# A change to a kernel

A Trainium2 kernel in raw Bass. Each change is traced through the code before it is run; then its result is given, and at the end why.

## The inputs

The reference program's inputs, by name, type and shape:

~~~text
x: float32 [16, 128, 256]
ctx_2048: float32 [16, 128, 256]
g_xattn: float32 [2]
g_ffn: float32 [2]
L0_xattn_Wq: float32 [256, 256]
L0_xattn_bq: float32 [256]
L0_xattn_Wkv: float32 [256, 512]
L0_xattn_bkv: float32 [512]
L0_xattn_Wp: float32 [256, 256]
L0_xattn_bp: float32 [256]
L0_ffn_w_norm: float32 [256]
L0_ffn_w_router: float32 [256, 32]
L0_ffn_w_gate: float32 [32, 256, 176]
L0_ffn_w_up: float32 [32, 256, 176]
L0_ffn_w_down: float32 [32, 176, 256]
L0_ffn_sw_gate: float32 [256, 704]
L0_ffn_sw_up: float32 [256, 704]
L0_ffn_sw_down: float32 [704, 256]
L0_ffn_w_shared_gate: float32 [256, 1]
L1_xattn_time_decay: float32 [256]
L1_xattn_time_first: float32 [256]
L1_ffn_gate_w: float32 [256, 8]
L1_ffn_w_gate: float32 [8, 256, 176]
L1_ffn_w_up: float32 [8, 256, 176]
L1_ffn_w_down: float32 [8, 176, 256]
L1_ffn_sw_gate: float32 [256, 352]
L1_ffn_sw_up: float32 [256, 352]
L1_ffn_sw_down: float32 [352, 256]
~~~

## The kernel

This version passes the check below. Parts that the changes do not touch are left out, as marked.

~~~python
from contextlib import ExitStack
import numpy as np
import concourse.bass as bass
from concourse import mybir
ALU = mybir.AluOpType
ACT = mybir.ActivationFunctionType
AX = mybir.AxisListType
F32 = mybir.dt.float32
BF16 = mybir.dt.bfloat16
F16 = mybir.dt.float16
U8 = mybir.dt.uint8
U16 = mybir.dt.uint16
# ... lines 13 to 19 left out
def program(nc, a, out, stop=None):
    x, ctx_in = a["x"], a["ctx_2048"]
    B, T, C = x.shape
# ... lines 23 to 35 left out
    G = 4
    NG = NT // G
# ... lines 38 to 47 left out
    with ExitStack() as whole:
# ... lines 49 to 53 left out
        bank = whole.enter_context(nc.psum_tensor("bank", [P, 8, 512], F32))
# ... lines 55 to 87 left out
        late_sems = ("turned_outputs", "outputs_copied", "projections", "projections_added", "group_statistics", "deviations",
                     "rows_normalised", "offsets_ready", "turned_rows", "rows_copied", "router_products", "logits_copied", "exponents_ready",
                     "router_exponentials", "choices_marked", "places_counted", "places_taken", "destinations_ready", "residuals_ready",
                     "slots_numbered", "slots_marked", "table_products", "rows_chosen", "gate_products", "gates_passed", "up_products", "hidden_ready", "shared_answers", "shared_answers_added",
                     "vector_steps", "scale_logs", "groups_combined")
        sm_ = {n: sem("f0_" + n) for n in late_sems}
# ... lines 94 to 112 left out
        before, every = sb("before", [P, P], BF16), sb("every", [P, P], BF16)
# ... lines 114 to 959 left out
        with ExitStack() as ffn:
# ... lines 961 to 1007 left out
            def shared_answers_tensor(pe, i, g, k0=0, k1=G):
# ... lines 1009 to 1011 left out
                for k in range(k0, k1):
                    n = i * G + k
                    if n >= 2:
                        pe.wait_ge(sm_["shared_answers_added"], n - 1)
# ... lines 1016 to 1033 left out
            def shared_answers_vector(ve, i, g, k0=0, k1=G):
                for k in range(k0, k1):
# ... lines 1036 to 1038 left out
                    ve.scalar_tensor_tensor(x_sb[:, t, :], bank[:, 6 + k % 2, 0:C], sgate[:, t:t + 1], x_sb[:, t, :],
                                            ALU.mult, ALU.add).then_inc(sm_["shared_answers_added"], 1)
# ... lines 1041 to 1303 left out
            with ExitStack() as experts:
# ... lines 1305 to 1332 left out
                def experts_tensor(pe):
# ... lines 1334 to 1363 left out
                    pe.wait_ge(sm_["shared_answers_added"], G)
# ... lines 1365 to 1433 left out
                def experts_pool(po):
# ... lines 1435 to 1437 left out
                    for e in range(AHEAD):
                        if e == 4:
                            po.wait_ge(sm_["hidden_ready"], NW0)
                        if e == 8:
                            po.wait_ge(sm_["shared_answers_added"], 2)
# ... lines 1443 to 1459 left out
            with ExitStack() as mixing:
# ... lines 1461 to 1481 left out
                with ExitStack() as keys:
# ... lines 1483 to 1565 left out
                    def second_answers_tensor(pe, g, k, at):
                        pe.wait_ge(sm_["hidden_ready"], NG * NW0 + NW1 * (g + 1))
                        for c, w in enumerate(WID1):
                            mm = pe.matmul(at, second_hidden_rows(g, c)[0:w, k * P:(k + 1) * P], v1d[0:w, c, :], start=c == 0, stop=c == NW1 - 1)
                        mm.then_inc(sm_["shared_answers"], 1)
                    def second_answers_vector(ve, g, k, at):
                        t = g * G + k
                        ve.wait_ge(mx_["rows_normalised"], g + 1)
                        ve.wait_ge(sm_["shared_answers"], (NG + g) * G + k + 1)
                        ve.scalar_tensor_tensor(x_sb[:, t, :], at, tgates[:, 3:4], x_sb[:, t, :], ALU.mult, ALU.add).then_inc(sm_["shared_answers_added"], 1)
                    def mixing_tensor(pe):
# ... lines 1577 to 1604 left out
                        def answers_taken(n):
                            pe.wait_ge(sm_["shared_answers_added"], n)
# ... lines 1607 to 1653 left out
                        shared_gate_tensor(pe, 2, 2, 3)
                        shared_up_tensor(pe, 2, 2, 2)
                        shared_gate_tensor(pe, 2, 2, 4)
                        turn_mixed(0)
                        shared_up_tensor(pe, 2, 2, 3)
                        shared_gate_tensor(pe, 2, 2, 5)
                        shared_up_tensor(pe, 2, 2, 4)
                        shared_gate_tensor(pe, 3, 3, 0)
                        shared_up_tensor(pe, 2, 2, 5)
                        shared_gate_tensor(pe, 3, 3, 1)
                        keys_taken(0)
                        turn_keys(1)
                        shared_answers_tensor(pe, 2, 2, 0, 1)
                        shared_answers_tensor(pe, 2, 2, 1, 2)
                        shared_answers_tensor(pe, 2, 2, 2, 3)
                        keys_taken(1)
                        turn_rows(0)
                        shared_answers_tensor(pe, 2, 2, 3, 4)
                        shared_up_tensor(pe, 3, 3, 0)
                        shared_gate_tensor(pe, 3, 3, 2)
                        shared_up_tensor(pe, 3, 3, 1)
                        shared_gate_tensor(pe, 3, 3, 3)
                        answers_taken(11)
                        router(0)
                        shared_up_tensor(pe, 3, 3, 2)
                        shared_gate_tensor(pe, 3, 3, 4)
                        shared_up_tensor(pe, 3, 3, 3)
                        rows_taken(0)
                        turn_keys(2)
                        mixed_taken(0)
                        turn_mixed(1)
                        shared_up_tensor(pe, 3, 3, 4)
                        shared_gate_tensor(pe, 3, 3, 5)
                        logits_taken(0)
                        places(0)
                        shared_up_tensor(pe, 3, 3, 5)
                        second_gate_tensor(pe, 0, 0)
                        places_taken(0)
                        shared_answers_tensor(pe, 3, 3, 0, 1)
                        shared_answers_tensor(pe, 3, 3, 1, 2)
                        shared_answers_tensor(pe, 3, 3, 2, 3)
                        second_gate_tensor(pe, 0, 1)
                        shared_answers_tensor(pe, 3, 3, 3, 4)
                        keys_taken(2)
                        turn_rows(1)
                        second_up_tensor(pe, 0, 0)
                        mixed_taken(1)
                        turn_mixed(2)
                        answers_taken(15)
                        router(1)
                        second_gate_tensor(pe, 0, 2)
                        second_up_tensor(pe, 0, 1)
                        rows_taken(1)
                        turn_keys(3)
                        second_up_tensor(pe, 0, 2)
                        logits_taken(1)
                        places(1)
                        second_gate_tensor(pe, 1, 0)
                        places_taken(1)
                        answers_taken(15)
                        second_answers_tensor(pe, 0, 0, bank[:, 6, 0:C])
                        second_gate_tensor(pe, 1, 1)
                        answers_taken(16)
                        second_answers_tensor(pe, 0, 1, bank[:, 7, 0:C])
                        answers_taken(17)
                        second_answers_tensor(pe, 0, 2, bank[:, 6, 0:C])
                        second_up_tensor(pe, 1, 0)
                        keys_taken(3)
                        turn_rows(2)
                        answers_taken(18)
                        second_answers_tensor(pe, 0, 3, bank[:, 7, 0:C])
                        second_gate_tensor(pe, 1, 2)
                        answers_taken(19)
                        router(2)
                        second_up_tensor(pe, 1, 1)
                        mixed_taken(2)
                        turn_mixed(3)
                        second_gate_tensor(pe, 2, 0)
                        logits_taken(2)
                        places(2)
# ... lines 1734 to 1746 stand in the diff
                        logits_taken(3)
                        places(3)
                        second_gate_tensor(pe, 2, 2)
                        second_up_tensor(pe, 2, 2)
# ... lines 1751 to 1765 stand in the diff
                        def count(name):
                            done[name] = done.get(name, 0) + 1
                            return done[name]
                        done = {}
                        def scales(g, name):
                            s = slice(g * G, (g + 1) * G)
                            ac.wait_ge(mx_[name + "_statistics"], g + 1)
                            ac.activation(std[:, s], mv[:, s, 1], ACT.Ln, bias=eps_ln[:], scale=1.0).then_inc(mx_["logs"], 1)
                            ac.wait_ge(mx_["logs"], count("logs"))
                            ac.activation(rstd[:, s], std[:, s], ACT.Exp, scale=-0.5).then_inc(mx_[name + "_scales"], 1)
                        def normalise(g, name, signal):
                            ac.wait_ge(mx_[name + "_offsets"], g + 1)
                            for t in tiles(g):
                                m = ac.activation(rows0[:, t, 0:C], x_sb[:, t, :], ACT.Identity, bias=nmr[:, t:t + 1], scale=rstd[:, t:t + 1])
                            m.then_inc(mx_[signal], 1)
                        def exponentials(g):
                            ac.wait_ge(mx_["keys_turned"], g + 1)
                            if g > 0:
                                ac.wait_ge(mx_["keys_summed"], g)
                            else:
                                ac.wait_ge(mx_["starts_ready"], 1)
                            if g >= 2:
                                ac.wait_ge(mx_["mixed_ready"], g - 1)
                            ac.activation(turns(ek[:])[:, :, 1:T], flat(4, 6).rearrange("p (s n) -> p s n", n=T)[:, :, 0:T - 1], ACT.Exp).then_inc(mx_["keys_raised"], 1)
                            for c in range(CK):
                                m = ac.activation(eu[:, g % 2, c, :], bank[:, 4 + c, :], ACT.Exp, bias=u_first[:, c:c + 1])
                            m.then_inc(mx_["exponentials"], 1)
                        def inverse(g):
                            ac.wait_ge(mx_["denominators"], g + 1)
                            if g >= 2:
                                ac.wait_ge(mx_["mixed_ready"], g - 1)
                            ac.activation(wide(inverses(g)), wide(eu[:, g % 2, :, :]), ACT.Ln).then_inc(mx_["denominator_logs"], 1)
                            ac.wait_ge(mx_["denominator_logs"], g + 1)
                            ac.activation(wide(inverses(g)), wide(inverses(g)), ACT.Exp, scale=-1.0).then_inc(mx_["inverses"], 1)
                        def copy_rows(g):
                            ac.wait_ge(mx_["rows_turned"], g + 1)
                            ac.copy(xT[:, :, g * 512:(g + 1) * 512], flat(4, 6).rearrange("p (c n) -> p c n", c=CK)).then_inc(mx_["rows_copied"], 1)
                        def copy_logits(g):
                            ac.wait_ge(mx_["router_products"], g + 1)
                            ac.copy(lg1[:, g * G:(g + 1) * G, :].rearrange("p k e -> p (k e)"), bank[:, 6, 0:G * E1]).then_inc(mx_["logits_copied"], 1)
                        def copy_places(g):
                            ac.wait_ge(mx_["places_counted"], g + 1)
                            if g >= 2:
                                ac.wait_ge(mx_["places_taken"], g - 1)
                            ac.copy(at1[:, g % 2, :], bank[:, 6, 0:G * E1]).then_inc(mx_["places_copied"], 1)
                        def router_exponentials(g):
                            s = slice(g * G, (g + 1) * G)
                            ac.wait_ge(mx_["exponents_ready"], g + 1)
                            ac.activation(ex1[:, s, :], ex1[:, s, :], ACT.Exp).then_inc(mx_["router_exponentials"], 1)
                        def silu1(g, c):
                            n, w = NG * NW0 + NW1 * g + c, WID1[c]
                            ac.wait_ge(sm_["gate_products"], n + 1)
                            ac.wait_ge(sm_["hidden_ready"], n - 1)
                            ac.activation(sil[0:w, n % 2, :], bank[0:w, 0, :], ACT.Silu).then_inc(sm_["gates_passed"], 1)
                        ac.wait_ge(mx_["decay_steps"], 2)
                        shared_scalar(ac, 1, 0, 1)
                        shared_scalar(ac, 1, 1, 2)
                        shared_scalar(ac, 1, 2, 3)
                        ac.wait_ge(s_got[0], 16 * G)
                        for c in range(CK):
                            m = ac.activation(fade[:, c, :], ctxT[:, c, 0:512], ACT.Identity, bias=decay[:, c:c + 1], scale=0.0)
                        m.then_inc(mx_["fades_spread"], 1)
                        shared_scalar(ac, 1, 3, 4)
                        shared_scalar(ac, 1, 4, 5)
                        shared_scalar(ac, 1, 5, 6)
                        shared_scalar(ac, 2, 0, 1)
                        ac.preload_act_table_set(LOGS)
                        scales(0, "first")
                        normalise(0, "first", "keys_normalised")
                        exponentials(0)
                        ac.preload_act_table_set(SILU)
                        shared_scalar(ac, 2, 1, 2)
                        ac.preload_act_table_set(LOGS)
                        inverse(0)
                        ac.preload_act_table_set(SILU)
                        shared_scalar(ac, 2, 2, 3)
                        shared_scalar(ac, 2, 3, 4)
                        shared_scalar(ac, 2, 4, 5)
                        ac.preload_act_table_set(LOGS)
                        scales(1, "first")
                        ac.preload_act_table_set(SILU)
                        shared_scalar(ac, 2, 5, 6)
# ... lines 1848 to 1926 left out
                    def mixing_vector(ve):
# ... lines 1928 to 1941 left out
                        def combine(g, answers):
                            ve.wait_ge(sm_["shared_answers_added"], answers)
# ... lines 1944 to 1951 left out
                        def first_statistics(g):
                            ve.wait_ge(sm_["groups_combined"], g + 1)
                            ve.wait_ge(sm_["shared_answers_added"], (g + 1) * G)
# ... lines 1955 to 2085 left out
                        def second_answers(g, k):
                            second_answers_vector(ve, g, k, bank[:, 6 + k % 2, 0:C])
# ... lines 2088 to 2097 left out
                        hidden0(1, 4)
                        first_statistics(0)
                        hidden0(1, 5)
                        offsets(0, "first")
                        combine(2, 4)
                        ve.wait_ge(sm_["groups_combined"], 2)
                        answers0(1, 0)
                        sum_keys(0)
                        denominators(0)
                        answers0(1, 1)
                        differences(0)
                        hidden0(2, 0)
                        answers0(1, 2)
                        answers0(1, 3)
                        hidden0(2, 1)
                        quotients(0)
                        hidden0(2, 2)
                        first_statistics(1)
                        hidden0(2, 3)
                        add_mixed(0)
                        offsets(1, "first")
                        hidden0(2, 4)
                        second_statistics(0)
                        hidden0(2, 5)
                        combine(3, 8)
                        ve.wait_ge(sm_["groups_combined"], 3)
                        answers0(2, 0)
                        offsets(0, "second")
                        sum_keys(1)
                        denominators(1)
                        answers0(2, 1)
                        differences(1)
                        hidden0(3, 0)
                        answers0(2, 2)
                        answers0(2, 3)
                        first_statistics(2)
                        hidden0(3, 1)
                        quotients(1)
                        offsets(2, "first")
                        hidden0(3, 2)
                        choose(0)
                        hidden0(3, 3)
                        add_mixed(1)
                        hidden0(3, 4)
                        sum_keys(2)
                        hidden0(3, 5)
                        second_statistics(1)
                        denominators(2)
                        ve.wait_ge(sm_["groups_combined"], 4)
                        answers0(3, 0)
                        differences(2)
                        offsets(1, "second")
                        answers0(3, 1)
                        answers0(3, 2)
                        quotients(2)
                        answers0(3, 3)
                        first_statistics(3)
                        second_hidden(0, 0)
                        place(0)
                        offsets(3, "first")
                        add_mixed(2)
                        second_statistics(2)
                        second_hidden(0, 1)
                        choose(1)
                        second_hidden(0, 2)
                        sum_keys(3)
                        second_answers(0, 0)
                        denominators(3)
                        offsets(2, "second")
                        place(1)
                        second_answers(0, 1)
                        differences(3)
                        second_answers(0, 2)
                        second_hidden(1, 0)
                        quotients(3)
                        choose(2)
                        second_hidden(1, 1)
                        add_mixed(3)
                        second_statistics(3)
                        second_hidden(1, 2)
# ... lines 2178 to 2195 stand in the diff
                    mixing_tensor(nc.tensor)
                    mixing_scalar(nc.scalar)
                    mixing_vector(nc.vector)
                with ExitStack() as experts1:
                    se = buffers(experts1)
                    erow1, erowT1 = se("erow1", [P, RING1, ROW1]), se("erowT1", [P, 2, CK, P])
                    esil1, eh1, ehT1 = se("esil1", [P, 2, F1]), se("eh1", [P, 2, F1]), se("ehT1", [FC, 2, 2, P])
                    yrow1 = se("yrow1", [P, YRING, C])
                    chosen1, summed1, target1 = se("chosen1", [P, 2, 2, K1]), se("summed1", [P, NB1, 2]), se("target1", [P, NB1], U32)
                    got_late = se("got_late", [P, 2 * G, K1 * C])
                    got_early = xT[:].rearrange("p c (t n) -> p (c t) n", n=K1 * C)
                    def got1(t):
                        return got_early[:, t, :] if t < 2 * G else got_late[:, t - 2 * G, :]
# ... lines 2209 to 2215 stand in the diff
                                sp.wait_ge(sx_["rows_turned"], E0 + b - RING1 + 1)
                                sp.wait_ge(sx_["payload_read"], E0 + b - RING1 + 1)
                            r = sp.value_load(row0_u[0:1, b:b + 1], min_val=0, max_val=ROWS1 - P)
                            sp.dma_start(erow1[:, b % RING1, :], dispatched1[ds(r, P), :]).then_inc(s_er1[b % RING1], 16)
                        sp.wait_ge(mx_["tables_ready"], 1)
                        sp.wait_ge(mx_["mixed_ready"], NG)
                        sp.wait_ge(mx_["mixed_turned"], NG)
                        sp.wait_ge(s_scatter1, 16 * NT * K1)
                        for b in range(NB1):
                            fetch_rows(b)
                        sp.wait_ge(sm_["hidden_ready"], NG * (NW0 + NW1))
                        for r in range(YRING):
                            sp.wait_ge(s_es[r], 16 * len(range(r, E0 + NB1, YRING)))
                        for t in range(NT):
                            sp.dma_start(got1(t), answered1[t * P * K1:(t + 1) * P * K1, :].rearrange("(p k) c -> p (k c)", k=K1)).then_inc(s_got[t // G], 16)
                        for i in range(2 * NG):
                            sp.wait_ge(sx_["halves_finished"], i + 1)
                            sp.dma_start(outr[:, 2 * i:2 * i + 2, :], x_sb[:, 2 * i:2 * i + 2, :]).then_inc(s_out, 16)
                        sp.wait_ge(s_out, 32 * NG)
                    def experts1_tensor(pe):
                        def turn_rows(b):
                            pe.wait_ge(s_er1[b % RING1], rows1_fetched(b))
                            if b >= 2:
                                pe.wait_ge(sx_["rows_scaled"], E0 + b - 1)
                            for c in range(CK):
                                mm = pe.transpose(bank[:, b % 2, c * P:(c + 1) * P], erow1[:, b % RING1, c * P:(c + 1) * P], ident[:])
                            mm.then_inc(sx_["rows_turned"], 1)
                        def load_owner(b):
                            expert[b] = pe.value_load(owner_u[0:1, b:b + 1], min_val=0, max_val=E1 - 1)
                        def hidden(b):
                            pe.wait_ge(sx_["rows_scaled"], E0 + b + 1)
                            if b >= 2:
                                pe.wait_ge(sx_["hidden"], E0 + b - 1)
                            for k in range(CK):
                                mm = pe.matmul(bank[:, 2 + b % 2, 0:2 * F1], erowT1[:, b % 2, k, :], w1gu[:, expert[b], k, :], start=k == 0, stop=k == CK - 1)
                            mm.then_inc(sx_["hidden_products"], 1)
                        def turn_hidden(b):
                            pe.wait_ge(sx_["hidden"], E0 + b + 1)
                            if b >= 2:
                                pe.wait_ge(sx_["hidden_copied"], E0 + b - 1)
                            for c in range(2):
                                mm = pe.transpose(bank[0:FC, 4 + b % 2, c * P:(c + 1) * P], eh1[:, b % 2, c * FC:(c + 1) * FC], ident[:])
                            mm.then_inc(sx_["hidden_turned"], 1)
                        def answer(b):
                            pe.wait_ge(sx_["hidden_copied"], E0 + b + 1)
                            if b >= 2:
                                pe.wait_ge(sx_["answers_weighted"], E0 + b - 1)
                            for c in range(2):
                                mm = pe.matmul(bank[:, 6 + b % 2, 0:C], ehT1[:, b % 2, c, :], w1d[:, expert[b], c, :], start=c == 0, stop=c == 1)
                            mm.then_inc(sx_["answers"], 1)
                            expert.pop(b)
                        expert = {}
                        pe.wait_ge(s_w1, 16 * 3 * E1)
# ... lines 2269 to 2275 stand in the diff
                                load_owner(b + 1)
                                turn_rows(b + 1)
                            if b < NB1:
                                hidden(b)
                            if 0 <= b - 1 < NB1:
                                turn_hidden(b - 1)
                            if b >= 2:
                                answer(b - 2)
# ... lines 2284 to 2293 stand in the diff
                        def copy_rows(b):
                            ac.wait_ge(sx_["rows_turned"], E0 + b + 1)
                            if b >= 2:
                                ac.wait_ge(sx_["hidden_products"], E0 + b - 1)
                            ac.copy(erowT1[:, b % 2, :, :].rearrange("p c n -> p (c n)"), bank[:, b % 2, 0:CK * P]).then_inc(sx_["rows_scaled"], 1)
                        def silu(b):
                            ac.wait_ge(sx_["hidden_products"], E0 + b + 1)
                            if b >= 2:
                                ac.wait_ge(sx_["hidden"], E0 + b - 1)
                            ac.activation(esil1[:, b % 2, :], bank[:, 2 + b % 2, 0:F1], ACT.Silu).then_inc(sx_["silu"], 1)
                        def weigh(b):
                            ac.wait_ge(sx_["answers"], E0 + b + 1)
                            ac.wait_ge(sx_["targets_ready"], E0 + b + 1)
                            if b >= YRING:
                                ac.wait_ge(s_es[b % YRING], 16 * ((E0 + b) // YRING))
                            ac.activation(yrow1[:, b % YRING, :], bank[:, 6 + b % 2, 0:C], ACT.Copy,
                                          scale=summed1[:, b, 1:2]).then_inc(sx_["answers_weighted"], 1)
                        copy_rows(0)
                        for b in range(NB1 + 2):
                            if b + 1 < NB1:
                                copy_rows(b + 1)
                            if b < NB1:
                                silu(b)
                            if b >= 2:
                                weigh(b - 2)
                    def experts1_vector(ve):
                        def read_payload(b):
                            ve.wait_ge(s_er1[b % RING1], rows1_fetched(b))
                            pay = erow1[:, b % RING1, C:C + K1].unsqueeze(1).broadcast_to([P, 2, K1])
                            both = erow1[:, b % RING1, C + K1:C + 3 * K1].rearrange("p (a k) -> p a k", k=K1)
                            ve.scalar_tensor_tensor(chosen1[:, b % 2, :, :], pay, owner1[:, b:b + 1], both, ALU.is_equal, ALU.mult).then_inc(sx_["payload_read"], 1)
                        def sum_payload(b):
                            ve.wait_ge(sx_["payload_read"], E0 + b + 1)
                            ve.tensor_reduce(summed1[:, b, :], chosen1[:, b % 2, :, :], AX.X, ALU.add).then_inc(sx_["payload_steps"], 1)
                        def aim(b):
                            ve.wait_ge(sx_["payload_steps"], E0 + b + 1)
                            ve.tensor_scalar(target1[:, b:b + 1], summed1[:, b, 0:1], FAR, None, ALU.add).then_inc(sx_["targets_ready"], 1)
                        def multiply(b):
                            ve.wait_ge(sx_["silu"], E0 + b + 1)
                            if b >= 2:
                                ve.wait_ge(sx_["hidden_turned"], E0 + b - 1)
                            ve.tensor_tensor(eh1[:, b % 2, :], esil1[:, b % 2, :], bank[:, 2 + b % 2, F1:2 * F1], ALU.mult).then_inc(sx_["hidden"], 1)
                        def copy_hidden(b):
                            ve.wait_ge(sx_["hidden_turned"], E0 + b + 1)
                            if b >= 2:
                                ve.wait_ge(sx_["answers"], E0 + b - 1)
                            ve.tensor_copy(ehT1[:, b % 2, :, :].rearrange("p c n -> p (c n)"), bank[0:FC, 4 + b % 2, 0:2 * P]).then_inc(sx_["hidden_copied"], 1)
                        for b in range(NB1 + 1):
                            if b < NB1:
                                read_payload(b)
                                multiply(b)
                                sum_payload(b)
                            if b >= 1:
                                copy_hidden(b - 1)
                            if b < NB1:
                                aim(b)
                        def finish_half(i):
                            g, s = i // 2, slice(2 * i, 2 * i + 2)
                            got = (got_early if g < 2 else got_late)[:, 2 * i % (2 * G):2 * i % (2 * G) + 2, :]
# ... lines 2353 to 2366 stand in the diff
                    def experts1_pool(po):
                        def scatter_answers(b):
                            po.wait_ge(sx_["targets_ready"], E0 + b + 1)
                            po.wait_ge(sx_["answers_weighted"], E0 + b + 1)
                            po.indirect_dma_start(out=answered1, out_offset=bass.IndirectOffsetOnAxis(ap=target1[:, b:b + 1], axis=0),
                                                  in_=yrow1[:, b % YRING, :], in_offset=None, bounds_check=NTOK * K1 - 1,
                                                  oob_is_err=False).then_inc(s_es[b % YRING], 16)
                        for b in range(NB1):
                            scatter_answers(b)
                    experts1_sync(nc.sync)
                    experts1_tensor(nc.tensor)
                    experts1_scalar(nc.scalar)
                    experts1_vector(nc.vector)
                    experts1_pool(nc.gpsimd)
                    for engine in (nc.tensor, nc.scalar, nc.vector, nc.gpsimd, nc.sync):
                        engine.wait_ge(s_out, 32 * NG)
def kernel(**inputs):
    import numpy as _np
    import concourse.bacc as _bacc
    from concourse.bass_utils import run_bass_kernel_spmd as _run
    nc = _bacc.Bacc("TRN2", target_bir_lowering=False, num_devices=1)
    arrays, args = {}, {}
    for name, value in inputs.items():
        arrays[f"in_{name}"] = _np.ascontiguousarray(value)
        args[name] = nc.dram_tensor(f"in_{name}", arrays[f"in_{name}"].shape, mybir.dt.from_np(arrays[f"in_{name}"].dtype),
                                    kind="ExternalInput").ap()
    result = nc.dram_tensor("result", inputs["x"].shape, F32, kind="ExternalOutput").ap()
    program(nc, args, result)
    return _run(nc, [arrays], core_ids=[0]).results[0]["result"]
~~~

## The check

Each version is built for the chip and then run in the instruction-level simulator with its race detector on. The run must end, and the outputs must be finite and agree with the reference within bounds. A version can fail by a data race, a semaphore race, a deadlock, NaN or inf, wrong values, a read of memory that it has not written, or a refusal by the build. The simulator fills memory that was never written with NaN and refuses most reads of bytes that still belong to an earlier tile. The race detector takes semaphore waits and drains, with what follows from them, as order. Queue order serves between TensorE's matmuls and transposes, except in the row-tile case below; on another engine it does not order a compute instruction's write after an earlier compute instruction's read, whatever the distance. It also counts as data races, when nothing orders them, two engines on one PSUM bank and 32-partition quadrant, reads included; two matmuls from different row tiles of one tiling mode into one bank and quadrant; and two Pool instructions in which different Q7 cores both read or both write the same 16 partitions, the cores being counted from each operand's start partition. A wait on an engine's compute instruction covers its earlier compute instructions. Most reads of SBUF or PSUM bytes last written under another tensor's name are refused, padding included.

## Change 1, to the kernel above

~~~diff
--- before.py
+++ after.py
@@ -1734,13 +1734,9 @@
                         second_up_tensor(pe, 1, 2)
                         second_gate_tensor(pe, 2, 1)
                         places_taken(2)
-                        answers_taken(19)
-                        second_answers_tensor(pe, 1, 0, bank[:, 6, 0:C])
                         second_up_tensor(pe, 2, 0)
                         rows_taken(2)
                         turn_rows(3)
-                        answers_taken(20)
-                        second_answers_tensor(pe, 1, 1, bank[:, 7, 0:C])
                         answers_taken(21)
                         router(3)
                         second_up_tensor(pe, 2, 1)
@@ -1751,15 +1747,11 @@
                         mixed_taken(3)
                         counts()
                         places_taken(3)
-                        answers_taken(21)
-                        second_answers_tensor(pe, 1, 2, bank[:, 6, 0:C])
                         second_gate_tensor(pe, 3, 0)
                         second_up_tensor(pe, 3, 0)
                         second_gate_tensor(pe, 3, 1)
                         second_up_tensor(pe, 3, 1)
                         second_gate_tensor(pe, 3, 2)
-                        answers_taken(22)
-                        second_answers_tensor(pe, 1, 3, bank[:, 7, 0:C])
                         second_up_tensor(pe, 3, 2)
                         answers_taken(23)
                     def mixing_scalar(ac):
@@ -2178,18 +2170,14 @@
                         offsets(3, "second")
                         second_answers(0, 3)
                         place(2)
-                        second_answers(1, 0)
-                        second_answers(1, 1)
                         second_hidden(2, 0)
                         choose(3)
                         second_hidden(2, 1)
                         place(3)
                         second_hidden(2, 2)
                         tables()
-                        second_answers(1, 2)
                         second_hidden(3, 0)
                         second_hidden(3, 1)
-                        second_answers(1, 3)
                         second_hidden(3, 2)
                     mixing_sync(nc.sync)
                     mixing_pool(nc.gpsimd)
@@ -2209,7 +2197,7 @@
                     def got1_group(g, k):
                         return (got_early if g < 2 else got_late)[:, (g % 2) * G:(g % 2 + 1) * G, k * C:(k + 1) * C]
                     def last_answers(g, k):
-                        return bank[:, ((g - (NG - 2)) * G + k) % 6, 0:C]
+                        return bank[:, ((g - 1) * G + k) % 6, 0:C]
                     def experts1_sync(sp):
                         def fetch_rows(b):
                             if b >= RING1:
@@ -2269,7 +2257,7 @@
                         pe.wait_ge(mx_["tables_ready"], 1)
                         load_owner(0)
                         pe.wait_ge(sm_["hidden_ready"], NG * (NW0 + NW1))
-                        pe.wait_ge(sm_["shared_answers_added"], (2 * NG - 2) * G)
+                        pe.wait_ge(sm_["shared_answers_added"], (NG + 1) * G)
                         turn_rows(0)
                         for b in range(NB1 + 2):
                             if b + 1 < NB1:
@@ -2284,10 +2272,10 @@
                         pe.wait_ge(sx_["rows_scaled"], E0 + NB1)
                         pe.wait_ge(sx_["hidden"], E0 + NB1)
                         pe.wait_ge(sx_["hidden_copied"], E0 + NB1)
-                        for g in (NG - 2, NG - 1):
+                        for g in range(1, NG):
                             for k in range(G):
                                 n = (NG + g) * G + k
-                                if n >= (2 * NG - 2) * G + 6:
+                                if n >= (NG + 1) * G + 6:
                                     pe.wait_ge(sm_["shared_answers_added"], n - 5)
                                 second_answers_tensor(pe, g, k, last_answers(g, k))
                     def experts1_scalar(ac):
@@ -2353,14 +2341,12 @@
                             ve.tensor_tensor(x_sb[:, s, :], x_sb[:, s, :], got[:, :, 0:C], ALU.add).then_inc(sx_["first_choices_added"], 1)
                             ve.wait_ge(sx_["first_choices_added"], i + 1)
                             ve.tensor_tensor(x_sb[:, s, :], x_sb[:, s, :], got[:, :, C:], ALU.add).then_inc(sx_["halves_finished"], 1)
-                        for k in range(G):
-                            second_answers_vector(ve, NG - 2, k, last_answers(NG - 2, k))
-                        for k in range(G - 1):
-                            second_answers_vector(ve, NG - 1, k, last_answers(NG - 1, k))
+                        for n in range(G, 2 * G + 2):
+                            second_answers_vector(ve, n // G, n % G, last_answers(n // G, n % G))
                         for g in range(NG):
-                            if g == 1:
-                                second_answers_vector(ve, NG - 1, G - 1, last_answers(NG - 1, G - 1))
-                            ve.wait_ge(sm_["shared_answers_added"], 2 * NG * G - (1 if g == 0 else 0))
+                            for n in range(2 * G + 2 * g, 2 * G + 2 * g + 2) if 0 < g else ():
+                                second_answers_vector(ve, n // G, n % G, last_answers(n // G, n % G))
+                            ve.wait_ge(sm_["shared_answers_added"], (NG + 2) * G + 2 + 2 * g)
                             ve.wait_ge(s_got[g], 32 * G)
                             finish_half(2 * g)
                             finish_half(2 * g + 1)
~~~

### Trace

1. Hunk by hunk.
- Hunk 1 (`mixing_tensor`): removes `answers_taken(19)` with `second_answers_tensor(pe, 1, 0, ...)` on bank 6, and `answers_taken(20)` with (1, 1) on bank 7. `answers_taken(21)` before `router(3)` stands as context.
- Hunk 2 (`mixing_tensor`): removes `answers_taken(21)` with (1, 2) and `answers_taken(22)` with (1, 3). `answers_taken(23)` at the end stands.
- Hunk 3 (`mixing_vector`): removes `second_answers(1, 0)` to `second_answers(1, 3)`, four increments of `shared_answers_added`.
- Hunk 4: `last_answers` maps to bank `((g - 1) * G + k) % 6`.
- Hunk 5: the PE entry wait falls from `(2 * NG - 2) * G` to `(NG + 1) * G`.
- Hunk 6: the PE tail loop runs over g in `range(1, NG)`, with the ring wait from `(NG + 1) * G + 6`.
- Hunk 7: the Vector tail takes six answers first, then two before each later group, and waits for `(NG + 2) * G + 2 + 2 * g`.

2. Constants. `G = 4`. The schedules call groups 0 to 3, and `sp.wait_ge(s_out, 32 * NG)` matches 2·NG DMAs of 16. The calls for group 3 beside `first_statistics(3)` give NG = 4, so NT = 16. Answers are numbered 0 to 15 for the first layer and 16 to 31 for the second, by `(NG + g) * G + k`.

3. New tail, PE side. For g=1, k=0, n = 20 and the bank is 0. For n = 25 the bank is 5. For n = 26 the bank is 0 again, with `26 >= 26`, so PE waits for `shared_answers_added` >= 21, which is the release of answer 20. For n = 28, bank 2 waits for 23, the release of answer 22. For n = 31 the bank is 5 and the wait is 26, the release of answer 25. The ring is consistent. Banks 0 to 5 were last used by blocks, and `rows_scaled`, `hidden` and `hidden_copied` are awaited at `E0 + NB1` ahead of the loop, which covers the readers of banks 0/1, 2/3 and 4/5.

4. New tail, Vector side. `range(G, 2 * G + 2)` is 4 to 9: (1,0) to (2,1), global answers 20 to 25. Group 0 then waits for 16 + 8 + 2 = 26, which is exactly that many. Group 1 takes n = 10, 11 and waits for 28; group 2 takes 12, 13 and waits for 30; group 3 takes 14, 15 and waits for 32. `finish_half` for group 1 needs tiles 4 to 7, answers 20 to 23, done at 26. Group 2 needs tiles 8 to 11, answers 24 to 27, done at 28. Group 3 needs all, done at 32. No tile is read before its second answer. In isolation, the tail arithmetic holds.

5. Does PE reach that tail? The entry wait is `(NG + 1) * G` = 20. Before it, in the same TensorE stream, `mixing_tensor` still holds waits on the same semaphore, so each must be held against the increments left. Sources: `shared_answers_vector` increments once per answer. Group 0 is complete in the experts phase, as `pe.wait_ge(sm_["shared_answers_added"], G)` there shows. `mixing_vector` calls `answers0(1, 0)` to `answers0(3, 3)`, 12 more, giving 16. `second_answers(0, 0)` to `second_answers(0, 3)` give 20. The body of `answers0` is left out, but the kept waits 15 to 19 around the g=0 answers and the final 32 agree with one increment each.

6. After hunk 3 no `second_answers(1, k)` remains in `mixing_vector`. The next increment, number 21, is the first instruction pair of the Vector tail: `second_answers_vector(ve, 1, 0, ...)` inside `experts1_vector`.

7. What stands before `router(3)` on PE? After `turn_rows(3)` comes
`answers_taken(21)`
`router(3)`.
The helper is printed: `pe.wait_ge(sm_["shared_answers_added"], n)`. The line wants 21. In the earlier version (1, 0) had been issued above it and Vector supplied number 21. Now the count can reach only 20 while PE stands there.

8. Could Vector run ahead and supply 21 from `experts1_vector`? Its first answer executes `ve.wait_ge(sm_["shared_answers"], (NG + g) * G + k + 1)`, which is 16 + 4 + 0 + 1 = 21. `shared_answers` is incremented by `shared_answers_tensor` and `second_answers_tensor`; PE has issued 20 of these increments, and its 21st is in the tail of `experts1_tensor`, far behind the blocked wait. Even before that, Vector meets `choose(3)` and `place(3)`, which by their names take group 3's logits and places, both produced after the blocked line. Either way there is a cycle: PE waits for Vector's increment 21, and that waits for PE's product 21.

9. Is another increment of `shared_answers_added` possible, from left-out lines? The group 3 wait of 32 for 32 answers, and `n - 5` as the slot release in the ring, both rely on exactly one increment per answer. An additional one would have made those waits slack and unsafe in the passing version. No printed line clears the semaphore.

10. The end of `mixing_tensor` repeats the problem: `answers_taken(23)` is kept while only 20 exist. Thus two stale waits remain, 21 and 23, and the first is met first.

11. Anything met earlier than the block? Up to `answers_taken(21)` the removed pieces only free banks 6 and 7. `places(2)` uses bank 6, and `places_taken(2)` still precedes; the following `turn_rows(3)` keeps `rows_taken(2)`. The removed waits 19 and 20 guarded the removed matmuls; `answers_taken(19)` before `router(2)` already covers the bank 6 reader of answer (0, 2). Bank 7's last use, answer (0, 3), is next overwritten by nothing printed ahead of the block. No new access appears before the wait, so no new race is visible there.

12. Weighing: the retimed tail is arithmetically sound, with banks and thresholds correct, but it is unreachable. The forecast is a deadlock on every schedule: TensorE stops at `answers_taken(21)` before `router(3)` with `shared_answers_added` at 20, and Vector, Scalar and the other engines then run dry behind it. The left-out parts of `answers0` are the small remaining uncertainty.

Verdict before the run: it deadlocks (chance of passing: 2 in 100).

### Result

The version deadlocked.

~~~text
DeadlockException: Deadlock detected!
simulate(): machine quiescent with 19 timeline(s) still parked — deadlock:
  core 0 I-16743: parked on SemWait { wait: SyncWait { sync_type: semaphore, id: 151, ant_name: Some("m_destinations_ready"), wait_mode: sem_ge_imm, wait_value: Some(4), wait_reg: None }, receive_overhead_ns: 8 }
  core 0 I-17232: parked on SemWait { wait: SyncWait { sync_type: semaphore, id: 143, ant_name: Some("f0_shared_answers_added"), wait_mode: sem_ge_imm, wait_value: Some(21), wait_reg: None }, receive_overhead_ns: 12 }
  core 0 I-17558: parked on SemWait { wait: SyncWait { sync_type: semaphore, id: 162, ant_name: Some("m_router_products"), wait_mode: sem_ge_imm, wait_value: Some(4), wait_reg: None }, receive_overhead_ns: 8 }
  core 0 I-18069: parked on SemWait { wait: SyncWait { sync_type: semaphore, id: 161, ant_name: Some("m_logits_copied"), wait_mode: sem_ge_imm, wait_value: Some(4), wait_reg: None }, receive_overhead_ns: 7 }
[cut]
~~~

## Trying a fix

Steps 7, 8 and 10 found it: `I-17232` waits for 21 on `f0_shared_answers_added`, which ends at 20. `I-17558`, wanting 4 on `m_router_products`, fits the missing `router(3)`. Both stale waits, 21 and 23, must become 20, which still covers answer (0, 3) in bank 7.

~~~diff
--- before.py
+++ after.py
@@ -1738,5 +1738,5 @@
                         rows_taken(2)
                         turn_rows(3)
-                        answers_taken(21)
+                        answers_taken(20)
                         router(3)
                         second_up_tensor(pe, 2, 1)
@@ -1754,5 +1754,5 @@
                         second_gate_tensor(pe, 3, 2)
                         second_up_tensor(pe, 3, 2)
-                        answers_taken(23)
+                        answers_taken(20)
                     def mixing_scalar(ac):
                         def count(name):
~~~

Vector reaches 20 through `second_answers(0, 3)`, whose product precedes both patched waits, so `router(3)` and the tail become reachable. Banks 6 and 7 stay guarded up to their last answers. The new risk is storage: group 1's rows from `second_hidden_rows` must now outlive groups 2 and 3 and the block buffers, and that helper is left out. A bank or lifetime fault could therefore still show, but the printed counts and bank ring agree. Chance of passing: 77 in 100.

The patched version passed the check.

The pass confirms that a wait for 20 at both places ends the deadlock, and it met no fault in the storage of group 1's rows, the forecast's open risk; the patched version was not run on a chip. It cures the fault and keeps the whole change. "Must become 20" is too strong: 20 is the highest count reachable there, and the second wait repeats the first. Neither hunk was tested alone.

## Why change 1 failed

The rule comes from the code: a `wait_ge` has to be met by increments that do not themselves depend on what stands behind it. In the starting kernel, `second_answers_tensor(pe, 1, 0, ...)` stood ahead of the wait and `mixing_vector` added that answer, so the count was reachable. A chip would hang as well (not run), since the cycle lies in the program's own waits; the Trainium skill's page "Debugging Trainium Hangs" names unsatisfiable semaphore waits as a cause.

The trace in hindsight. The forecast of the trace was right. Steps 5 to 8 decide it: 4 + 12 + 4 = 20 increments against a wait for 21. Step 5 rested on the left-out body of `answers0`, and step 8 read the needs of `choose(3)` and `place(3)` from their names; the wait that parked at 21 shows that the count stayed below 21, and the pass with waits for 20 shows that it reaches 20, which bears out step 5. Step 10's second stale wait, 23, is real by the same count but was not reached in the failing run; the patched version has 20 there. The tail arithmetic of steps 3 and 4 was not reached in the failing run either; the patched version leaves the tail unchanged and passed with it.

To carry over. When increments are moved from one phase to a later one, recount every absolute wait on that semaphore that is left ahead of their new place, including waits whose lines the diff shows only as context.
